# A change to a kernel

A Trainium2 kernel in raw Bass. Each change is traced through the code before it is run; then its result is given, and at the end why.

## The inputs

From the reference program:

~~~python
kernel_name = 'mk_gps_d1_gnn_r32_1caf4e'
~~~

The reference program's inputs, by name, type and shape:

~~~text
x: float32 [3125, 256]
src: int32 [50000]
dst: int32 [50000]
edge_attr_128: float32 [50000, 128]
L0_gnn_W_edge: float32 [128, 256]
L0_gnn_b_edge: float32 [256]
L0_gnn_W1: float32 [256, 256]
L0_gnn_b1: float32 [256]
L0_gnn_W2: float32 [256, 256]
L0_gnn_b2: float32 [256]
L0_gnn_eps: float32 []
L0_gnn_gamma: float32 [256]
L0_gnn_beta: float32 [256]
L0_mix_Wq: float32 [256, 256]
L0_mix_Wkv: float32 [512, 256]
L0_mix_Wproj: float32 [256, 256]
L0_mix_bproj: float32 [256]
L0_ffn_Wr: float32 [256, 8]
L0_ffn_br: float32 [8]
L0_ffn_ln_g: float32 [8, 256]
L0_ffn_ln_b: float32 [8, 256]
L0_ffn_W1: float32 [8, 256, 1024]
L0_ffn_b1: float32 [8, 1024]
L0_ffn_W2: float32 [8, 1024, 256]
L0_ffn_b2: float32 [8, 256]
~~~

## The kernel

This version passes the check below. Parts that the changes do not touch are left out, as marked.

~~~python
import concourse.bass as bass
from concourse import mybir
from contextlib import ExitStack
F32 = mybir.dt.float32
F32R = mybir.dt.float32r
I32 = mybir.dt.int32
ALU = mybir.AluOpType
ACT = mybir.ActivationFunctionType
AX = mybir.AxisListType
PE = mybir.EngineType.PE
DVE = mybir.EngineType.DVE
ACT_ENGINE = mybir.EngineType.Activation
POOL = mybir.EngineType.Pool
P = 128
NODES, DIM = 3125, 256
# ... lines 16 to 18 left out
HALVES = DIM // P
# ... lines 20 to 23 left out
GT = 6
GROUP = GT * P
GROUPS = -(-EDGES // GROUP)
TAIL = EDGES - (GROUPS - 1) * GROUP
PAIRS = GT // 2
# ... lines 29 to 59 left out
    def __init__(self, eng, sem, base=0):
        self.eng, self.sem, self.base, self.n = eng, sem, base, 0
# ... lines 62 to 65 left out
def build(nc, a, out):
    with ExitStack() as ctx:
        def sb(name, shape, dt=F32):
            return ctx.enter_context(nc.sbuf_tensor(name, shape, dt))
        def sem(name):
            return ctx.enter_context(nc.semaphore(name))
# ... lines 72 to 83 left out
        wts = sb("wts", [P, 10752])
        def view(t, lo, *dims):
            n = 1
            for d in dims:
                n *= d
            v = t[:, lo:lo + n]
            if len(dims) == 2:
                v = v.rearrange("p (a b) -> p a b", b=dims[1])
            if len(dims) == 3:
                v = v.rearrange("p (a b c) -> p a b c", b=dims[1], c=dims[2])
            return v
        ea = view(work, 0, 2, GT, EDGE_DIM)
        xg_work = view(work, 1536, 2, GT, DIM)
        xg = [xg_work[:, 0], xg_work[:, 1]]
        msg = view(work, 4608, 2, GT, DIM)
        onehot = view(work, 7680, 2, GT, P)
        table_stage = view(work, 1536, STAGES * CHUNK_TILES, DIM).rearrange("p (u t) d -> p u t d", u=STAGES)
        w_natural = view(work, 7168, 8, DIM)
        z1 = view(work, 0, 2, HALVES, COLS)
        y_cur = [view(work, o, HALVES, CHUNK_TILES * TILE) for o in (0, 1250, 5120, 6370, 7620)]
        ob = view(work, 6400, 2, 2 * CHUNK_TILES, P)
        oa = view(work, 0, 2, 2 * CHUNK_TILES, P)
        rt = view(work, 0, 6, TILES, EXPERTS)
        oh = work[:, 5120:5120 + 4 * CHUNK_TILES * LIST].rearrange("p (u s t c) -> p u s t c", u=2, s=2, t=CHUNK_TILES)
        tok = view(work, 0, TOKS, DIM)
        xeT = view(work, 1024, 2, HALVES, P)
        hid = view(work, 1536, 2, HIDDEN)
        ys = view(work, 3584, YS, DIM)
        raw = [wts[:, u * W_PIECE:(u + 1) * W_PIECE] for u in range(RAWS)]
        raw_hi = [nc.alloc_sbuf_tensor_at(f"raw_hi{u}", [P, W_PIECE], F32R, offset=wts_offset + 4 * (RAWS + u) * W_PIECE)
                  for u in range(RAWS)]
        raw_lo = [nc.alloc_sbuf_tensor_at(f"raw_lo{u}", [P, W_PIECE], F32R, offset=wts_offset + 4 * (2 * RAWS + u) * W_PIECE)
                  for u in range(RAWS)]
        bias = view(wts, 5376, 2, HIDDEN + DIM)
        wsplit = nc.alloc_sbuf_tensor_at("wsplit", [P, 2, 2 * W_COLS], F32R, offset=hT_offset)
        xeT_hi = nc.alloc_sbuf_tensor_at("xeT_hi", [P, 2, HALVES, P], F32R, offset=work_offset + 4 * 5120)
        xeT_lo = nc.alloc_sbuf_tensor_at("xeT_lo", [P, 2, HALVES, P], F32R, offset=work_offset + 4 * 5632)
        hidT_hi = nc.alloc_sbuf_tensor_at("hidT_hi", [P, HIDDEN // P, P], F32R, offset=work_offset + 4 * 6144)
        hidT_lo = nc.alloc_sbuf_tensor_at("hidT_lo", [P, HIDDEN // P, P], F32R, offset=work_offset + 4 * 7168)
        h_hi = nc.alloc_sbuf_tensor_at("h_hi", [P, 2, HALVES, COLS], F32R, offset=work_offset + 4 * 1792)
        h_lo = nc.alloc_sbuf_tensor_at("h_lo", [P, 2, HALVES, COLS], F32R, offset=work_offset + 4 * 3584)
        z_hi = nc.alloc_sbuf_tensor_at("z_hi", [P, 2, HALVES, COLS], F32R, offset=work_offset + 4 * 5376)
        z_lo = nc.alloc_sbuf_tensor_at("z_lo", [P, 2, HALVES, COLS], F32R, offset=work_offset + 4 * 7168)
        agg = view(wts, 5120, DIM)
        early = wts[:, 5376:]
        dst_i = early[0:GROUPS, 0:GROUP].bitcast(I32)
        dst_f = early[0:GROUPS, 768:768 + GROUP]
        rel = early[0:GROUPS, 1536:1536 + GROUP]
        src_i = early[0:GROUPS, 2304:2304 + GROUP].bitcast(I32)
        src_f = early[0:GROUPS, 3072:3072 + GROUP]
        span = early[0:GROUPS, 3840:3840 + GROUP]
        qn = view(early, 2304, HALVES, COLS)
        dinv = view(early, 3200, 2, HALVES, COLS)
        relT = sb("relT", [P, GROUPS, GT])
        srcT = sb("srcT", [P, GROUPS, GT], I32)
        idx_cur = sb("idx_cur", [P, GT], I32)
        base_row = sb("base_row", [1, P], I32)
        miss_i = sb("miss_i", [1, 1], I32)
        gstat = sb("gstat", [GROUPS, 4])
        w_edge = sb("w_edge", [P, DIM])
        eaT = sb("eaT", [P, 2, GT, P])
        w1 = sb("w1", [P, HALVES, DIM])
        w2_offset = next_offset()
        w2 = sb("w2", [P, HALVES, DIM])
        w1_hi = sb("w1_hi", [P, HALVES, DIM], F32R)
        w1_lo = sb("w1_lo", [P, HALVES, DIM], F32R)
        w2_hi = sb("w2_hi", [P, HALVES, DIM], F32R)
        w2_lo = nc.alloc_sbuf_tensor_at("w2_lo", [P, HALVES, DIM], F32R, offset=w2_offset)
        wqT = sb("wqT", [P, HALVES, DIM])
        wkvT = sb("wkvT", [P, HALVES, 2 * DIM])
        wpT = sb("wpT", [P, HALVES, DIM])
        wr = sb("wr", [P, HALVES, EXPERTS])
        turn_route = sb("turn_route", [P, HALVES * (P + EXPERTS)])
        wc = turn_route[:, P:P + HALVES * EXPERTS].rearrange("p (h e) -> p h e", h=HALVES)
        wc_rows = sb("wc_rows", [P, HALVES, 2 * XROWS - EXPERTS])
        xw = sb("xw", [XROWS, SPLIT * TILE])
        br = sb("br", [P, EXPERTS])
        b_edge = sb("b_edge", [P, DIM])
        cvec = sb("cvec", [P, 5, HALVES])
# ... lines 163 to 171 left out
        ident = sb("ident", [P, P])
# ... lines 173 to 206 left out
        banks = ctx.enter_context(nc.psum_tensor("banks", [P, 8 * 512], F32))
        bank = [banks[:, i * 512:(i + 1) * 512] for i in range(8)]
# ... lines 209 to 220 left out
        xw_T = sem("xw_T")
        xw_scaled = sem("xw_scaled")
        top_ready = sem("top_ready")
        top_T = sem("top_T")
        miss_known = sem("miss_known")
        small_in = sem("small_in")
        ids_in = sem("ids_in")
        pool_chain = sem("pool_chain")
        pool_passed = sem("pool_passed")
        consts_made = sem("consts_made")
        dve_chain = sem("dve_chain")
        var_ready = sem("var_ready")
        sd_ready = sem("sd_ready")
        ln_ready = sem("ln_ready")
        xn_ready = sem("xn_ready")
        rows_ready = sem("rows_ready")
        rows_stored = [sem(f"rows_stored{i}") for i in range(STAGES)]
        ids_memset = sem("ids_memset")
        rel_ready = sem("rel_ready")
        ids_T = sem("ids_T")
        tables_ready = sem("tables_ready")
        wT_ready = sem("wT_ready")
        wT_copied = sem("wT_copied")
        ea_in = [sem(f"ea_in{u}") for u in range(2)]
        idx_ready = sem("idx_ready")
        h_zero = sem("h_zero")
        xg_in = [[sem(f"xg_in{u}_{q}") for q in range(PAIRS)] for u in range(NB)]
        eaT_ps = sem("eaT_ps")
        eaT_ready = sem("eaT_ready")
        e_ready = sem("e_ready")
        sums_done = sem("sums_done")
        msg_ready = sem("msg_ready")
        onehot_ready = sem("onehot_ready")
        agg_ready = sem("agg_ready")
        agg_read = sem("agg_read")
        agg_copied = sem("agg_copied")
        agg_T = sem("agg_T")
        mx_h = sem("mx_h")
        mx_kv = sem("mx_kv")
        mx_kv_out = sem("mx_kv_out")
        mx_k = sem("mx_k")
        mx_q = sem("mx_q")
        mx_q_out = sem("mx_q_out")
        mx_qT = sem("mx_qT")
        mx_ctx = sem("mx_ctx")
        ctx_masked = sem("ctx_masked")
        attn_w_ps = sem("attn_w_ps")
        attn_w_copied = sem("attn_w_copied")
        den_ps = sem("den_ps")
        den_out = sem("den_out")
        den_inv = sem("den_inv")
        qn_ready = sem("qn_ready")
        ao_ps = sem("ao_ps")
        ao_ready = sem("ao_ready")
        pass_done = sem("pass_done")
        pass_tables = sem("pass_tables")
        pass_T = sem("pass_T")
        pass_begun = sem("pass_begun")
        edges_done = sem("edges_done")
        x_again = sem("x_again")
        w12_high = sem("w12_high")
        w12_low = sem("w12_low")
        h_high = sem("h_high")
        h_low = sem("h_low")
        z_low = sem("z_low")
        z1_ps = sem("z1_ps")
        z1_ready = sem("z1_ready")
        z2_ps = sem("z2_ps")
        z2_ready = sem("z2_ready")
        bn_sd = sem("bn_sd")
        bn_step = sem("bn_step")
        y_relu = sem("y_relu")
        y_sum = sem("y_sum")
# ... lines 294 to 347 left out
            v = nodes[:, :, c * CHUNK_TILES * TILE:(c + 1) * CHUNK_TILES * TILE]
            return v.rearrange("q h (p k) -> q h k p", k=CHUNK_TILES)
        def node_rows(dram, sbuf, c):
            d = dram[c * CHUNK_TILES * TILE:(c + 1) * CHUNK_TILES * TILE, :].rearrange("(p t) d -> p (t d)", p=TILE)
            sbuf = sbuf.rearrange("p t d -> p (t d)")
            return [(d[0:DMA_ROWS], sbuf[0:DMA_ROWS]), (d[DMA_ROWS:TILE], sbuf[DMA_ROWS:TILE])]
        def load_edges(sp, g, n, u, fresh):
            if not fresh:
                sp.wait_ge(eaT_ps, n - 1)
            rows = a["edge_attr_128"][bass.ds(g * GROUP, GROUP), :].rearrange("(p j) d -> p (j d)", j=GT)
            sp.dma_start(ea[:, u].rearrange("p j d -> p (j d)"), rows).then_inc(ea_in[u], 16)
        def load_tail(sp, n, u):
            sp.wait_ge(eaT_ps, n - 1)
            sp.dma_start(ea[0:TAIL, u, 0], a["edge_attr_128"][(GROUPS - 1) * GROUP:EDGES, :]).then_inc(ea_in[u], 16)
        def transpose_edges(pe, n, r, u, fresh=False, tiles=GT):
            pe.wait_ge(ea_in[u], 16 * (r + 1))
            if not fresh:
                pe.wait_ge(eaT_ready, n)
            for j in range(tiles):
                last = nc.tensor.transpose(bank[j // 3][:, (j % 3) * P:(j % 3 + 1) * P], ea[:, u, j], ident[:])
            return last
        def embed_edges(pe, n, u, fresh=False):
            pe.wait_ge(eaT_ready, n + 1)
            for q in range(PAIRS):
                if not fresh:
                    pe.wait_ge(sums_done, PAIRS * (n - 1) + q + 1)
                b = bank[2 + q]
                for k in range(2):
                    last = nc.tensor.matmul(b[:, k * DIM:(k + 1) * DIM], eaT[:, u, 2 * q + k], w_edge[:],
                                            start=True, stop=True)
                last.then_inc(e_ready, 1)
        def embed_tail(pe, n, u):
            pe.wait_ge(eaT_ready, n + 1)
            pe.wait_ge(sums_done, PAIRS * n)
            nc.tensor.matmul(bank[2][:, 0:DIM], eaT[:, u, 0], w_edge[:], start=True, stop=True).then_inc(e_ready, PAIRS)
        def aggregate_tail(pe, n, u):
            pe.wait_ge(agg_copied, n)
            pe.wait_ge(agg_read, n)
            pe.wait_ge(onehot_ready, n + 1)
            pe.wait_ge(msg_ready, PAIRS * (n + 1))
            nc.tensor.matmul(bank[5][:, 0:DIM], onehot[:, u, 0], msg[:, u, 0], start=True, stop=True).then_inc(agg_ready, 1)
# ... lines 389 to 395 stand in the diff
                    pe.wait_ge(msg_ready, PAIRS * n + j // 2 + 1)
                last = nc.tensor.matmul(bank[5][:, 0:DIM], onehot[:, u, j], msg[:, u, j], start=(j == 0), stop=(j == GT - 1))
            last.then_inc(agg_ready, 1)
        def turn_window(pe, n):
            pe.wait_ge(agg_copied, n + 1)
            pe.wait_ge(agg_read, n)
            for h in range(HALVES):
                last = nc.tensor.transpose(bank[5][:, DIM + h * P:DIM + (h + 1) * P], agg[:, h * P:(h + 1) * P], ident[:])
            last.then_inc(agg_T, 1)
        def copy_window(act, n):
            act.wait_ge(agg_ready, n + 1)
            act.wait_ge(agg_T, n)
            nc.scalar.copy(agg, bank[5][:, 0:DIM]).then_inc(agg_copied, 1)
        def copy_edges(act, n, u, fresh, alone=0):
            act.wait_ge(eaT_ps, n + 1)
            if not fresh:
                act.wait_ge(e_ready, PAIRS * (n - 1 + alone))
            nc.scalar.copy(eaT[:, u].rearrange("p (b k) c -> p b (k c)", b=2), eaT_out).then_inc(eaT_ready, 1)
        def copy_tail(act, n, u):
            act.wait_ge(eaT_ps, n + 1)
            act.wait_ge(e_ready, PAIRS * (n - 1))
            nc.scalar.copy(eaT[:, u, 0], eaT_out[:, 0, 0:P]).then_inc(eaT_ready, 1)
        def relu_tail(act, n, u):
            act.wait_ge(sums_done, PAIRS * (n + 1))
            nc.scalar.activation(msg[:, u, 0], msg[:, u, 0], ACT.Relu).then_inc(msg_ready, PAIRS)
        def relu_messages(act, n, u):
            for q in range(PAIRS):
                act.wait_ge(sums_done, PAIRS * n + q + 1)
                nc.scalar.activation(msg[:, u, 2 * q:2 * q + 2], msg[:, u, 2 * q:2 * q + 2], ACT.Relu
                                     ).then_inc(msg_ready, 1)
        def mark_window(dve, g, u):
            nc.vector.tensor_tensor(onehot[:, u], iota_f[:].unsqueeze(1).to_broadcast([P, GT, P]),
                                    relT[:, bass.ds(g, 1)].rearrange("p a j -> p (a j)").unsqueeze(2).to_broadcast([P, GT, P]),
                                    ALU.is_equal).then_inc(onehot_ready, 1)
        def mark_from_psum(dve, g, u):
            dve.wait_ge(mx_ctx, g // 2)
            nc.vector.tensor_tensor(onehot[:, u], numbers.unsqueeze(1).to_broadcast([P, GT, P]),
                                    relT[:, g].unsqueeze(2).to_broadcast([P, GT, P]), ALU.is_equal).then_inc(onehot_ready, 1)
        def mark_tail(dve, u):
            nc.vector.tensor_scalar(onehot[:, u, 0], iota_f[:], relT[:, GROUPS - 1, 0:1], None, ALU.is_equal
                                    ).then_inc(onehot_ready, 1)
        def add_tail(dve, n, r, b, u):
            dve.wait_ge(e_ready, PAIRS * (n + 1))
            dve.wait_ge(xg_in[b][0], 32 * r + 16)
            nc.vector.tensor_tensor(msg[:, u, 0], bank[2][:, 0:DIM], xg[b][:, 0], ALU.add).then_inc(sums_done, PAIRS)
        def add_nodes(dve, n, r, b, u):
            for q in range(PAIRS):
                dve.wait_ge(e_ready, PAIRS * n + q + 1)
                dve.wait_ge(xg_in[b][q], 32 * (r + 1))
                nc.vector.tensor_tensor(msg[:, u, 2 * q:2 * q + 2],
                                        bank[2 + q][:].rearrange("p (k c) -> p k c", k=2),
                                        xg[b][:, 2 * q:2 * q + 2], ALU.add).then_inc(sums_done, 1)
        def add_window(dve, n, start, mixed, fresh=False):
            dve.wait_ge(agg_T, n + 1)
            if not fresh:
                dve.wait_ge(agg_read, n)
            dve.wait_ge(mx_h, mixed)
            w = hT[:, :, bass.ds(start, WINDOW)]
            nc.vector.tensor_tensor(w, bank[5][:, DIM:2 * DIM].rearrange("p (h c) -> p h c", h=HALVES),
                                    w, ALU.add).then_inc(agg_read, 1)
        def mixed_by(n):
            return min(TILES, n // 2 + 1)
        def rounds_of(b):
            return len(range(b, GROUPS, NB))
        def raw_piece(i):
            e, q = i // W_PIECES, i % W_PIECES
            first = HALVES * HIDDEN // W_PIECE
            if q < first:
                k, c = q * W_PIECE // HIDDEN, q * W_PIECE % HIDDEN
                return a["L0_ffn_W1"][e][k * P:(k + 1) * P, c:c + W_PIECE], raw[i % RAWS]
            rows = W_PIECE // DIM * P
            return (a["L0_ffn_W2"][e][(q - first) * rows:(q - first + 1) * rows, :].rearrange("(c p) d -> p c d", p=P),
                    raw[i % RAWS].rearrange("p (c d) -> p c d", d=DIM))
        def load_raw(sp, i):
            if i >= RAWS:
                sp.wait_ge(raw_low, i - RAWS + 1)
            d, s = raw_piece(i)
            sp.dma_start(s, d).then_inc(raw_in[i % RAWS], 16)
        def store_split(sp, i):
            e, lo = i // W_PIECES, i % W_PIECES * W_PIECE
            sp.wait_ge(raw_low, i + 1)
            sp.dma_start(split_table[e, :, lo:lo + W_PIECE], raw_hi[i % RAWS][:].bitcast(F32)).then_inc(split_stored[i % RAWS], 16)
            sp.dma_start(split_table[e, :, W_COLS + lo:W_COLS + lo + W_PIECE], raw_lo[i % RAWS][:].bitcast(F32)).then_inc(split_stored[i % RAWS], 16)
        def round_high(act, i):
            act.wait_ge(raw_in[i % RAWS], 16 * (i // RAWS + 1))
            if i >= RAWS:
                act.wait_ge(split_stored[i % RAWS], 32 * (i // RAWS))
            nc.scalar.copy(raw_hi[i % RAWS][:], raw[i % RAWS]).then_inc(raw_high, 1)
        def round_low(dve, i):
            dve.wait_ge(raw_high, i + 1)
            if i >= RAWS:
                dve.wait_ge(split_stored[i % RAWS], 32 * (i // RAWS))
            nc.vector.tensor_tensor(raw_lo[i % RAWS][:], raw[i % RAWS], raw_hi[i % RAWS][:].bitcast(F32), ALU.subtract
                                    ).then_inc(raw_low, 1)
# ... lines 490 to 609 left out
        def _(pool):
# ... lines 611 to 615 left out
            step(nc.gpsimd.memset(ident[:], 0.0))
            nc.gpsimd.affine_select(out=ident[:], in_=ident[:], compare_op=ALU.not_equal, fill=1.0, base=0,
# ... lines 618 to 621 left out
            nc.gpsimd.tensor_copy(turn_route[:, 0:P], ident[:]).then_inc(consts_made, 1)
            nc.gpsimd.tensor_copy(turn_route[:, P + HALVES * EXPERTS:], ident[:]).then_inc(consts_made, 1)
# ... lines 624 to 637 left out
            for n in range(GROUPS):
                rows, tiles = (P, GT) if n < GROUPS - 1 else (TAIL, 1)
                if n >= NB:
                    pool.wait_ge(sums_done, PAIRS * (n - NB + 1))
# ... lines 642 to 647 left out
            with pool.If(again > 0):
                with pool.Fori(0, WINDOWS) as w:
                    with pool.Fori(0, GROUPS) as g:
                        m = w * GROUPS + g
                        pool.wait_ge(sums_done, PAIRS * (m + GROUPS))
                        for q in range(PAIRS):
# ... lines 654 to 658 left out
                        for j in range(GT):
# ... lines 660 to 713 left out
        def _(pe):
# ... lines 715 to 718 left out
            def x_transpose(c):
                pe.wait_ge(xn_ready, CHUNK_TILES * (c + 1))
                pe.wait_ge(xT_copied, 3 * c)
                for k in range(CHUNK_TILES):
                    for h in range(HALVES):
                        o = ((k % 2) * HALVES + h) * TILE
                        last = nc.tensor.transpose(bank[k // 2][:, o:o + TILE],
                                                   xs[0:TILE, c * CHUNK_TILES + k, h * P:(h + 1) * P], ident[0:TILE, 0:TILE])
# ... lines 727 to 745 left out
            nc.tensor.transpose(bank[6][0:1, 0:GROUPS], gstat[:, 0:1], ident[0:GROUPS, 0:GROUPS])
            for j in range(GT):
                nc.tensor.transpose(bank[4][:, j * GROUPS:(j + 1) * GROUPS], rel[:, j:GROUP:GT], ident[0:GROUPS, 0:GROUPS])
            nc.tensor.transpose(bank[4][:, GT * GROUPS:(GT + 1) * GROUPS], rel[:, 0:P], ident[0:GROUPS, 0:GROUPS])
            for j in range(GT):
                nc.tensor.transpose(bank[5][:, j * GROUPS:(j + 1) * GROUPS], src_f[:, j:GROUP:GT], ident[0:GROUPS, 0:GROUPS])
            nc.tensor.transpose(bank[5][:, GT * GROUPS:(GT + 1) * GROUPS], src_f[:, 0:P], ident[0:GROUPS, 0:GROUPS]).then_inc(ids_T, 1)
# ... lines 753 to 759 left out
            for rb in range(8):
                for k in range(HALVES):
# ... lines 762 to 767 left out
                    last = nc.tensor.transpose(o, w_natural[:, rb, k * P:(k + 1) * P], ident[:])
# ... lines 769 to 773 left out
            def transpose_group(n):
                transpose_edges(pe, n, n // 2, n % 2, n == 0, GT if n < GROUPS - 1 else 1).then_inc(eaT_ps, 1)
# ... lines 776 to 800 left out
            def context_transpose():
                pe.wait_ge(ctx_masked, 4)
                pe.wait_ge(mx_qT, TILES)
                for h in range(HALVES):
                    last = nc.tensor.transpose(bank[6][:, h * P:(h + 1) * P], ctx_m[:, h], ident[:])
                last.then_inc(attn_w_ps, 1)
            def attn_weights():
                pe.wait_ge(attn_w_copied, 1)
                for h in range(HALVES):
                    last = nc.tensor.matmul(bank[7][:, h * DIM:(h + 1) * DIM], ctxT[:, h], wpT[:, h], start=True, stop=True)
                last.then_inc(attn_w_ps, 1)
            def attn_den(c):
                if c == 0:
                    pe.wait_ge(attn_w_copied, 2)
                    pe.wait_ge(mx_qT, TILES)
                if c >= 1:
                    pe.wait_ge(den_out, 2 * c)
                if c >= 2:
                    pe.wait_ge(ao_ready, 2 * c - 2)
                for h in range(HALVES):
                    last = nc.tensor.matmul(bank[6 + h][:, 0:COLS], ksum_m[:, h], qT[:, h, c * COLS:(c + 1) * COLS],
                                            start=True, stop=True)
                last.then_inc(den_ps, 1)
            def attn_out(c):
                pe.wait_ge(qn_ready, c + 1)
                pe.wait_ge(den_out, 2 * min(c + 2, COL_CHUNKS))
                if c >= 1:
                    pe.wait_ge(ao_ready, 2 * c)
                for o in range(HALVES):
                    for h in range(HALVES):
                        last = nc.tensor.matmul(bank[6 + o][:, 0:COLS], attn_w[:, h, o * P:(o + 1) * P], qn[:, h],
                                                start=(h == 0), stop=(h == 1))
                    last.then_inc(ao_ps, 1)
            pe.wait_ge(xT_copied, 3 * CHUNKS)
            transpose_group(0)
# ... lines 836 to 843 stand in the diff
                    embed_edges(pe, n, n % 2, n == 0)
                else:
                    embed_tail(pe, n, n % 2)
                if n == 0:
                    pe.wait_ge(top_ready, 1)
# ... lines 849 to 854 stand in the diff
                    if n % 2 == 0:
                        mix_kv(n // 2)
                    else:
                        mix_q(n // 2)
                        mix_context(n // 2)
                if n == 2 * TILES:
                    context_transpose()
                if n >= DEN0 and (n - DEN0) % 2 == 0 and (n - DEN0) // 2 < COL_CHUNKS:
                    attn_den((n - DEN0) // 2)
                if n >= DEN0 + 3 and (n - DEN0 - 3) % 2 == 0:
                    attn_out((n - DEN0 - 3) // 2)
            turn_window(pe, GROUPS - 2)
            aggregate_tail(pe, GROUPS - 1, (GROUPS - 1) % 2)
            turn_window(pe, GROUPS - 1)
            again = pe.value_load(miss_i[0:1, 0:1], min_val=0, max_val=1)
            with pe.If(again > 0):
                pe.wait_ge(pass_tables, 3)
                for j in range(GT):
                    nc.tensor.transpose(bank[4][:, j * GROUPS:(j + 1) * GROUPS], rel[:, j:GROUP:GT], ident[0:GROUPS, 0:GROUPS])
                nc.tensor.transpose(bank[4][:, GT * GROUPS:(GT + 1) * GROUPS], rel[:, 0:P], ident[0:GROUPS, 0:GROUPS]).then_inc(pass_T, 1)
                pe.wait_ge(pass_done, 1)
                with pe.Fori(0, WINDOWS) as w:
                    with pe.Fori(0, GROUPS) as g:
                        n = (w + 1) * GROUPS + g
                        transpose_edges(pe, n, n - GROUPS + GROUPS // 2, 0).then_inc(eaT_ps, 1)
                        embed_edges(pe, n, 0)
                        aggregate(pe, n, 0)
                        turn_window(pe, n)
            with pe.Else():
                pe.nop()
            pe.wait_ge(edges_done, 1)
            def mlp1_first():
                for o in range(HALVES):
                    for k in range(HALVES):
                        last = nc.tensor.matmul(bank[o][:, 0:COLS], w1[:, k, o * P:(o + 1) * P], hT[:, k, 0:COLS],
                                                start=(k == 0), stop=(k == 1))
                    last.then_inc(z1_ps, 1)
            def mlp1(c, u):
                pe.wait_ge(w12_low, 2)
                pe.wait_ge(h_low, c)
                for o in range(HALVES):
                    pe.wait_ge(z1_ready, 2 * (c - 1) + o + 1)
                    for k in range(HALVES):
                        for m, (w, h) in enumerate(((w1_hi, h_hi), (w1_lo, h_hi), (w1_hi, h_lo))):
                            last = nc.tensor.matmul(bank[o][:, 0:COLS], w[:, k, o * P:(o + 1) * P], h[:, u, k],
                                                    start=(k == 0 and m == 0), stop=(k == 1 and m == 2))
                    last.then_inc(z1_ps, 1)
            def mlp2(c, u):
                pe.wait_ge(w12_low, 2)
                for o in range(HALVES):
                    if c >= 1:
                        pe.wait_ge(z2_ready, 2 * (c - 1) + o + 1)
                    for k in range(HALVES):
                        pe.wait_ge(z_low, 2 * c + k + 1)
                        for m, (w, z) in enumerate(((w2_hi, z_hi), (w2_lo, z_hi), (w2_hi, z_lo))):
                            last = nc.tensor.matmul(bank[2 + o][:, 0:COLS], w[:, k, o * P:(o + 1) * P], z[:, u, k],
                                                    start=(k == 0 and m == 0), stop=(k == 1 and m == 2))
                    last.then_inc(z2_ps, 1)
            mlp1_first()
            for c in range(1, COL_CHUNKS):
                mlp1(c, c % 2)
                mlp2(c - 1, (c - 1) % 2)
                if c == 2:
                    attn_out(COL_CHUNKS - 1)
            mlp2(COL_CHUNKS - 1, (COL_CHUNKS - 1) % 2)
            for k in range(SPLIT):
                last = nc.tensor.transpose(bank[7][0:TILE, k * XROWS:(k + 1) * XROWS], xw[:, k * TILE:(k + 1) * TILE],
                                           ident[0:XROWS, 0:XROWS])
# ... lines 923 to 964 left out
            def slot_transpose(j, u, r, fresh):
# ... lines 966 to 968 left out
                for k in range(HALVES):
                    last = nc.tensor.transpose(bank[0][:, k * P:(k + 1) * P], tok[:, u, k * P:(k + 1) * P], ident[:])
# ... lines 971 to 985 left out
            def slot_hidden_transpose(j, u, fresh):
                for c in range(2):
# ... lines 988 to 990 left out
                    for k in range(4):
                        last = nc.tensor.transpose(bank[3 + c][:, k * P:(k + 1) * P],
                                                   hid[:, u, (4 * c + k) * P:(4 * c + k + 1) * P], ident[:])
# ... lines 994 to 1045 left out
        def _(act):
# ... lines 1047 to 1061 left out
            def copy_xT(c):
                act.wait_ge(xT_ps, c + 1)
                for b, m in enumerate((2, 2, 1)):
                    t = c * CHUNK_TILES + 2 * b
                    nc.scalar.copy(qT[:, :, t * TILE:(t + m) * TILE].rearrange("p h (m c) -> p h m c", m=m),
# ... lines 1067 to 1075 left out
            nc.scalar.copy(wqT[:], bank[3][:].rearrange("p (k c) -> p k c", k=2)).then_inc(wT_copied, 1)
            for k in range(2):
                nc.scalar.copy(wkvT[:, k], bank[4 + k][:]).then_inc(wT_copied, 1)
            nc.scalar.copy(wpT[:], bank[6][:].rearrange("p (k c) -> p k c", k=2)).then_inc(wT_copied, 1)
# ... lines 1080 to 1083 left out
            def mix_kv(t):
# ... lines 1085 to 1090 left out
                nc.scalar.copy(v_t[0:TILE, :, 0:P], bank[6][0:TILE, DIM:2 * DIM].rearrange("p (h c) -> p h c", h=HALVES)
# ... lines 1092 to 1098 left out
            def copy_context():
                act.wait_ge(attn_w_ps, 1)
                nc.scalar.copy(ctxT[:], bank[6][:, 0:HALVES * P].rearrange("p (h c) -> p h c", h=HALVES)
                               ).then_inc(attn_w_copied, 1)
            def copy_attn_w():
                act.wait_ge(attn_w_ps, 2)
                nc.scalar.copy(attn_w[:], bank[7][:].rearrange("p (h c) -> p h c", h=2)).then_inc(attn_w_copied, 1)
            def attn_den(c):
                act.wait_ge(den_ps, c + 1)
                if c >= 2:
                    act.wait_ge(qn_ready, c - 1)
                for h in range(HALVES):
                    nc.scalar.activation(dinv[:, c % 2, h], bank[6 + h][:, 0:COLS],
                                         ACT.Identity, bias=tiny[:]).then_inc(den_out, 1)
            def attn_bias(c):
                for o in range(HALVES):
                    act.wait_ge(ao_ps, 2 * c + o + 1)
                    nc.scalar.activation(qT[:, o, c * COLS:(c + 1) * COLS], bank[6 + o][:, 0:COLS], ACT.Identity,
                                         bias=cvec[:, BPROJ, o:o + 1]).then_inc(ao_ready, 1)
            def copy_group(n):
                if n < GROUPS - 1:
                    copy_edges(act, n, n % 2, n < 2)
                else:
                    copy_tail(act, n, n % 2)
            copy_group(0)
            act.wait_ge(xw_done, CHUNKS)
            nc.scalar.copy(xw[:], bank[7][0:XROWS, 0:SPLIT * TILE]).then_inc(xw_copied, 1)
            for n in range(GROUPS):
                if n + 1 < GROUPS:
                    copy_group(n + 1)
                if 1 <= n <= 2 * TILES:
                    if n % 2 == 1:
                        mix_kv(n // 2)
                    else:
                        mix_q(n // 2 - 1)
                if n == DEN0:
                    copy_attn_w()
                if n > DEN0 and (n - DEN0 - 1) % 2 == 0 and (n - DEN0 - 1) // 2 < COL_CHUNKS:
# ... lines 1137 to 1148 stand in the diff
                if n >= 2:
                    round_high(act, n - 2)
                if n == 4:
                    act.wait_ge(weights_in, WEIGHT_DMAS * 16)
                    nc.scalar.copy(w1_hi[:], w1[:]).then_inc(w12_high, 1)
                if n == 6:
                    nc.scalar.copy(w2_hi[:], w2[:]).then_inc(w12_high, 1)
            copy_window(act, GROUPS - 1)
            again = act.value_load(miss_i[0:1, 0:1], min_val=0, max_val=1)
            with act.If(again > 0):
                with act.Fori(0, WINDOWS) as w:
                    with act.Fori(0, GROUPS) as g:
                        n = (w + 1) * GROUPS + g
                        copy_edges(act, n, 0, False, 1)
                        relu_messages(act, n, 0)
                        copy_window(act, n)
            with act.Else():
                act.nop()
            def high_h(c, u):
                if c == 1:
                    act.wait_ge(edges_done, 1)
                if c >= 3:
                    act.wait_ge(z1_ps, 2 * (c - 2) + 2)
                nc.scalar.copy(h_hi[:, u], hT[:, :, c * COLS:(c + 1) * COLS]).then_inc(h_high, 1)
            def mlp1(c, u):
                for o in range(HALVES):
                    act.wait_ge(z1_ps, 2 * c + o + 1)
                    if c >= 2:
                        act.wait_ge(z_low, 2 * (c - 2) + o + 1)
                    nc.scalar.activation(z1[:, u, o], bank[o][:, 0:COLS], ACT.Relu, bias=cvec[:, B1, o:o + 1]
                                         ).then_inc(z1_ready, 1)
            def mlp2(c):
                for o in range(HALVES):
                    act.wait_ge(z2_ps, 2 * c + o + 1)
                    nc.scalar.activation(hT[:, o, c * COLS:(c + 1) * COLS], bank[2 + o][:, 0:COLS], ACT.Identity,
                                         bias=cvec[:, B2, o:o + 1]).then_inc(z2_ready, 1)
            high_h(1, 1)
            mlp1(0, 0)
            for c in range(1, COL_CHUNKS):
                if c + 1 < COL_CHUNKS:
                    high_h(c + 1, (c + 1) % 2)
                mlp1(c, c % 2)
                mlp2(c - 1)
                if c == 2:
                    attn_bias(COL_CHUNKS - 1)
            mlp2(COL_CHUNKS - 1)
            act.wait_ge(bn_step, 1)
            nc.scalar.activation(bns[:, 1], bns[:, 0], ACT.Sqrt).then_inc(bn_sd, 1)
            act.wait_ge(bn_step, 2)
            for c in range(CHUNKS):
                for o in range(HALVES):
# ... lines 1200 to 1235 left out
            def slot_copy(j, fresh):
                for c in range(2):
# ... lines 1238 to 1240 left out
                    nc.scalar.copy(hidT_hi[:, 4 * c:4 * c + 4], bank[3 + c][:].rearrange("p (k c) -> p k c", k=4)
                                   ).then_inc(hidT_high, 1)
            def slot_high(j, u, fresh):
# ... lines 1244 to 1246 left out
                nc.scalar.copy(xeT_hi[:, u], xeT[:, u]).then_inc(xe_hi, 1)
# ... lines 1248 to 1279 left out
        def _(dve):
# ... lines 1281 to 1332 left out
            tail = slice((GT + 1) * GROUPS - 1, (GT + 1) * GROUPS)
            nc.vector.tensor_copy(srcT[:], bank[5][:, 0:GT * GROUPS].rearrange("p (j g) -> p g j", j=GT)
                                  ).then_inc(tables_ready, 1)
            nc.vector.tensor_copy(relT[:], bank[4][:, 0:GT * GROUPS].rearrange("p (j g) -> p g j", j=GT)
# ... lines 1337 to 1356 left out
            def mix_h(t):
                if t >= 2:
                    dve.wait_ge(agg_read, 2 * t - 3)
# ... lines 1360 to 1371 left out
                nc.vector.scalar_tensor_tensor(out=k_t[0:TILE], in0=ek[0:TILE], scalar=1.0, in1=bank[6][0:TILE, 0:DIM],
                                               op0=ALU.min, op1=ALU.add).then_inc(mx_k, 1)
            def mix_q(t):
                dve.wait_ge(mx_q_out, 2 * t + 2)
                nc.vector.scalar_tensor_tensor(out=qT[:, :, t * TILE:(t + 1) * TILE], in0=eq[:], scalar=1.0, in1=by_half(bank[6]),
                                               op0=ALU.min, op1=ALU.add).then_inc(mx_qT, 1)
            def mask_context():
                dve.wait_ge(mx_ctx, TILES)
                for h in range(HALVES):
                    c = bank[7][:, h * (P + 2):h * (P + 2) + P + 1]
                    nc.vector.tensor_tensor(ctx_m[:, h], c[:, 0:P], blocks[:], ALU.mult).then_inc(ctx_masked, 1)
                    nc.vector.tensor_scalar(ksum_m[:, h], blocks[:], c[:, P:P + 1], None, ALU.mult
                                            ).then_inc(ctx_masked, 1)
            def attn_inverse(c, k):
                n = COLS // 2
                d = dinv[:, c % 2, k // 2, k % 2 * n:(k % 2 + 1) * n]
                dve.wait_ge(den_out, 2 * c + 2)
                nc.vector.reciprocal(d, d).then_inc(den_inv, 1)
            def attn_norm(c):
                dve.wait_ge(den_inv, PIECES * (c + 1))
                if c >= 1:
                    dve.wait_ge(ao_ps, 2 * c)
                nc.vector.scalar_tensor_tensor(out=qn, in0=dinv[:, c % 2], scalar=1e6,
                                               in1=qT[:, :, c * COLS:(c + 1) * COLS],
                                               op0=ALU.min, op1=ALU.mult).then_inc(qn_ready, 1)
            def windows_from(g):
                return nc.values_load_multi_w_load_instructions(base_row[0:1, g:g + GT], engines=(DVE,), min_val=0,
                                                                max_val=NODES - 1)[1]
            dve.wait_ge(h_zero, 1)
            h_group(0)
            for n in range(GROUPS):
                if n + 1 < GROUPS:
# ... lines 1404 to 1411 stand in the diff
                elif n < 2 or n > 2 * TILES:
                    mark_window(dve, n, n % 2)
                else:
                    if n == 2:
                        dve.wait_ge(mx_ctx, 1)
                        step(nc.vector.tensor_copy(numbers, iota_f[:]))
                    mark_from_psum(dve, n, n % 2)
                if n % 2 == 1 and n < 2 * TILES:
                    mix_k(n // 2)
                if n == 2 * TILES:
                    mask_context()
                c, late = (n - DEN0 - 1) // 2, (n - DEN0 - 1) % 2
                if 0 <= c < COL_CHUNKS and not last:
                    attn_inverse(c, 2 * late)
                if last:
# ... lines 1427 to 1432 stand in the diff
                    starts = windows_from(n - 1)
                if n >= 3:
                    round_low(dve, n - 3)
                if n == 5:
                    dve.wait_ge(w12_high, 1)
                    nc.vector.tensor_tensor(w1_lo[:], w1[:], w1_hi[:].bitcast(F32), ALU.subtract).then_inc(w12_low, 1)
                if n == 7:
                    dve.wait_ge(w12_high, 2)
                    nc.vector.tensor_tensor(w2_lo[:], w2[:], w2_hi[:].bitcast(F32), ALU.subtract).then_inc(w12_low, 1)
                if 0 <= c < COL_CHUNKS and not last:
                    attn_inverse(c, 2 * late + 1)
                    if late:
                        attn_norm(c)
            for n in range(GROUPS - 2, GROUPS):
                add_window(dve, n, starts[n % GT], TILES)
            round_low(dve, SPLITS - 1)
            again = dve.value_load(miss_i[0:1, 0:1], min_val=0, max_val=1)
            with dve.If(again > 0):
                nc.vector.tensor_scalar(rel, rel, float(WINDOW), None, ALU.is_ge).then_inc(pass_tables, 1)
                dve.wait_ge(pass_tables, 1)
                nc.vector.scalar_tensor_tensor(out=rel, in0=dst_f, scalar=float(4 * FAR), in1=rel,
                                               op0=ALU.add, op1=ALU.mult).then_inc(pass_tables, 1)
                dve.wait_ge(pass_tables, 2)
                nc.vector.tensor_scalar(rel, rel, float(4 * FAR), None, ALU.subtract).then_inc(pass_tables, 1)
                dve.wait_ge(pass_tables, 3)
                dve.wait_ge(pass_T, 1)
                nc.vector.tensor_copy(relT[:, 0:GROUPS - 1],
                                      bank[4][:, 0:GT * GROUPS].rearrange("p (j g) -> p g j", j=GT)[:, 0:GROUPS - 1]
                                      ).then_inc(pass_tables, 1)
                nc.vector.memset(relT[:, GROUPS - 1], -4.0 * FAR).then_inc(pass_tables, 1)
                dve.wait_ge(pass_tables, 5)
                nc.vector.tensor_copy(relT[:, GROUPS - 1, 0:1], bank[4][:, (GT + 1) * GROUPS - 1:(GT + 1) * GROUPS]
                                      ).then_inc(pass_done, 1)
                with dve.Fori(0, WINDOWS) as w:
                    dve.wait_ge(pass_done, w + 1)
                    dve.sem_inc(pass_begun, 1)
                    with dve.Fori(0, GROUPS) as g:
# ... lines 1470 to 1472 left out
                        add_window(dve, n, w * WINDOW, TILES)
                    nc.vector.tensor_scalar(relT[:], relT[:], float(WINDOW), None, ALU.subtract).then_inc(pass_done, 1)
                dve.wait_ge(agg_read, (WINDOWS + 1) * GROUPS)
            with dve.Else():
                dve.nop()
            dve.wait_ge(agg_read, GROUPS)
# ... lines 1479 to 1731 left out
~~~

## The check

Each version is built for the chip and then run in the instruction-level simulator with its race detector on. The run must end, and the outputs must be finite and agree with the reference within bounds. A version can fail by a data race, a semaphore race, a deadlock, NaN or inf, wrong values, a read of memory that it has not written, or a refusal by the build. The simulator fills memory that was never written with NaN and refuses most reads of bytes that still belong to an earlier tile. The race detector takes semaphore waits and drains, with what follows from them, as order. Queue order serves between TensorE's matmuls and transposes, except in the row-tile case below; on another engine it does not order a compute instruction's write after an earlier compute instruction's read, whatever the distance. It also counts as data races, when nothing orders them, two engines on one PSUM bank and 32-partition quadrant, reads included; two matmuls from different row tiles of one tiling mode into one bank and quadrant; and two Pool instructions in which different Q7 cores both read or both write the same 16 partitions, the cores being counted from each operand's start partition. A wait on an engine's compute instruction covers its earlier compute instructions. Most reads of SBUF or PSUM bytes last written under another tensor's name are refused, padding included.

## Change 1, to the kernel above

~~~diff
--- before.py
+++ after.py
@@ -389,7 +389,6 @@
         def aggregate(pe, n, u, fresh=False):
             if not fresh:
                 pe.wait_ge(agg_copied, n)
-                pe.wait_ge(agg_read, n)
             pe.wait_ge(onehot_ready, n + 1)
             for j in range(GT):
                 if j % 2 == 0:
@@ -836,8 +835,6 @@
             x_route(4)
             pe.wait_ge(wT_copied, 4)
             for n in range(GROUPS):
-                if n >= 2:
-                    turn_window(pe, n - 2)
                 if n + 1 < GROUPS:
                     transpose_group(n + 1)
                 if n < GROUPS - 1:
@@ -849,6 +846,8 @@
                     nc.tensor.transpose(bank[6][0:1, 0:GROUPS], gstat[:, 1:2], ident[0:GROUPS, 0:GROUPS]).then_inc(top_T, 1)
                 if n == DEN0:
                     attn_weights()
+                if n >= 2:
+                    turn_window(pe, n - 2)
                 if n >= 1:
                     aggregate(pe, n - 1, (n - 1) % 2, n == 1)
                 if n < 2 * TILES:
@@ -1137,12 +1136,12 @@
                     attn_den((n - DEN0 - 1) // 2)
                 if n >= DEN0 + 4 and (n - DEN0 - 4) % 2 == 0:
                     attn_bias((n - DEN0 - 4) // 2)
-                if n >= 1:
-                    copy_window(act, n - 1)
                 if n < GROUPS - 1:
                     relu_messages(act, n, n % 2)
                 else:
                     relu_tail(act, n, n % 2)
+                if n >= 1:
+                    copy_window(act, n - 1)
                 if n == 2 * TILES:
                     act.wait_ge(consts_in, CONST_DMAS * 16)
                     copy_context()
@@ -1404,8 +1403,6 @@
                     h_group(n + 1)
                 last = n == GROUPS - 1
                 if n >= 2:
-                    add_window(dve, n - 2, starts[(n - 2) % GT], mixed_by(n + 1), n == 2)
-                if n >= 2:
                     dve.wait_ge(agg_ready, n - 1)
                 if last:
                     mark_tail(dve, n % 2)
@@ -1427,6 +1424,8 @@
                     add_tail(dve, n, n // NB, n % NB, n % 2)
                 else:
                     add_nodes(dve, n, n // NB, n % NB, n % 2)
+                if n >= 2:
+                    add_window(dve, n - 2, starts[(n - 2) % GT], mixed_by(n + 1), n == 2)
                 if n % 2 == 0 and 2 <= n <= 2 * TILES:
                     mix_q(n // 2 - 1)
                 if n >= 1 and (n - 1) % GT == 0:
~~~

### Trace

1. Hunks in order.
 - `aggregate` loses `pe.wait_ge(agg_read, n)` (PE, bank 5 columns 0:256, semaphore `agg_read`).
 - The PE loop moves `turn_window(pe, n - 2)` from the head of the trip to just before `aggregate(pe, n - 1, ...)` (bank 5 columns 256:512, `agg`, `agg_T`).
 - The ACT loop moves `copy_window(act, n - 1)` behind `relu_messages`/`relu_tail` (bank 5 read, `agg` write, `agg_copied`).
 - The DVE loop moves `add_window(dve, n - 2, ...)` behind `add_nodes`/`add_tail` (bank 5 read, `hT`, `agg_read`). The `agg_ready` wait stays in place.

2. Does the new order close a cycle? PE trip n first needs `agg_copied` n-1 in `turn_window(n-2)`. ACT gives that at the end of trip n-1, from `copy_window(n-2)`. That copy waits `agg_ready` n-1 and `agg_T` n-2, both from PE trip n-1. `turn_window(n-2)` also waits `agg_read` n-2, given by DVE trip n-1 in `add_window(n-3)`, which needs `agg_T` n-2 from PE trip n-1. Everything points back to an earlier trip.

3. Does the ACT move stall messages? `relu_messages(n)` waits `sums_done`, from DVE `add_nodes(n)`, which waits `e_ready` from `embed_edges` in PE trip n, ahead of the turn. ACT's later `copy_window(n-1)` waits `agg_ready` n from `aggregate(n-1)`, whose messages were made in ACT trip n-1. It is reachable.

4. DVE's own waits: `mix_h(t)` waits `agg_read` 2t-3. If it runs for t=(n+1)//2 inside `h_group(n + 1)`, the bound is at most n-2. The `add_window` calls of earlier trips, 0 to n-3, supply n-2. The body of `h_group` is left out, but its place ahead of `add_window(n-2)` is the same as before. `windows_from(n - 1)` still follows `add_window`, so `starts` keeps its value: at n=7 window 5 uses the old list, then the list is replaced.

5. SBUF `agg`: `copy_window(n-1)` rewrites it only after `act.wait_ge(agg_T, n-1)`, the end of `turn_window(n-2)`. `onehot`: `mark_window`/`mark_from_psum` for slot n%2 still follow `dve.wait_ge(agg_ready, n - 1)`, the end of `aggregate(n-2)`. Both are ordered.

6. Bank 5 is shared by columns: `aggregate` writes `bank[5][:, 0:DIM]`, and `add_window` reads `bank[5][:, DIM:2 * DIM]`, both over 128 partitions. The Trainium skill's PSUM page says that PE and VectorE on one bank and quadrant at once collide, even at disjoint columns. What now keeps `add_window(n-2)` and `aggregate(n-1)` apart?

7. Run n=2. PE: `turn_window(0)` waits `agg_copied` 1 and `agg_read` 0, transposes into bank 5 and sets `agg_T`=1. Then `aggregate(1)` waits `agg_copied` 1, `onehot_ready` 2, `msg_ready` 4, 5, 6. DVE: `add_window(0, fresh)` waits `agg_T` 1 and `mx_h`, then reads bank 5. The onehot count 2 comes from `mark_window(1)` in DVE trip 1; messages 4 to 6 come from ACT after `add_nodes(1)`, also trip 1; `agg_copied` 1 comes from ACT trip 1. None follows the DVE read of trip 2. The deleted wait would have been `agg_read` >= 1, exactly that read.

8. Could the reverse order hold, with the read after the matmuls? Before `add_window(0)`, DVE trip 2 waits `agg_ready` 1, which is `aggregate(0)`; `aggregate(1)` gives 2. `add_nodes(2)` waits `e_ready` 7 to 9 from `embed_edges(2)`, issued before `aggregate(1)`. `agg_T` 1 covers only the turn ahead of it. So neither direction is ordered.

9. Middle trip n=20: `aggregate(19)` waits `agg_copied` 19, `onehot_ready` 20 and `msg_ready` 58 to 60; `add_window(18)` waits `agg_T` 19 and `agg_read` 18. The same gap opens. `turn_window(19)` one trip later does wait `agg_read` 19, so the transposed columns are not overwritten early; the fault is the bank overlap.

10. A second pair: ACT `copy_window(n-1)` needs `agg_ready` n and `agg_T` n-1, neither of which follows `add_window(n-2)` any more. ACT and DVE reads of bank 5 may overlap, a conflict by the check too. At the tail, `aggregate_tail` keeps its `agg_read` wait, so only the regular trips are exposed. The guarded `again` loop is serial up to `turn_window`, and `aggregate` there also lacks the wait on the previous read.

11. Ranking: no cycle in the printed lines; data and column contents keep their guards. The first fault met is the unordered pair at n=2, PE writing bank 5 in `aggregate(1)` against DVE reading it in `add_window(0)`. It is structural, and the now adjacent turn and matmuls make overlap likely as well. The forecast is a PSUM bank race.

Verdict before the run: it fails with a data race (chance of passing: 3 in 100).

### Result

The version failed with a data race.

~~~text
PsumBankConflict: PSUM bank conflict (core 0): DVE READ(banks) and the earlier PE WRITE(banks) both use PSUM bank 5, partitions 0-31, and nothing orders them: the earlier instruction is PE instruction #184 and engine DVE is only synchronized with PE instructions through #178.
Prior Instruction I-2729 :  PE Matmult out=[dt.float32@banks_set+2560:[[4096, 128], [1, 256]]] in=[dt.float32@work_set+7424:[[9216, 128], [1, 256]], dt.float32@work_set+9088:[[9216, 128], [1, 128]]] start_tensor_calc=False stop_tensor_calc=True tile_size=(128, 128) tile_position=(0, 0)  update:S[agg_ready]++1
Current Instruction I-9821 : DVE TensorTensor out=[dt.float32@hT_set:R[DVE_tmp_9824][[6528, 128], [3264, 2], [1, 128]]] in=[dt.float32@banks_set+2816:[[4096, 128], [1, 256]], dt.float32@hT_set:R[DVE_tmp_9824][[6528, 128], [3264, 2], [1, 128]]] op=AluOpType.add  update:S[agg_read]++1
~~~

## Trying a fix

Steps 6 to 8 found it: DVE's `add_window(0)` reads bank 5 (`banks_set+2816`) while `aggregate(1)` writes `banks_set+2560`; the writer is PE #184, DVE is synchronized through #178. PE must wait for the read again; inside `aggregate` this also cures step 10.

~~~diff
--- before.py
+++ after.py
@@ -390,4 +390,5 @@
             if not fresh:
                 pe.wait_ge(agg_copied, n)
+                pe.wait_ge(agg_read, n)
             pe.wait_ge(onehot_ready, n + 1)
             for j in range(GT):
~~~

`aggregate(n-1)` now follows `add_window(n-2)`, and ACT's `copy_window(n-1)` follows both through `agg_ready`. No cycle shows: that read needs `turn_window(n-2)` and `embed_edges(n)`, both issued earlier in PE trip n. All the moved calls stay moved. The remaining risk is an order in left-out `h_group` or mixing lines that relied on the old positions; the printed waits make it small. Chance of passing: 92 in 100.

The patched version passed the check.

The pass confirms that the deleted wait was enough: all moved calls keep their new places. The patch cures the fault at the cost of one line of the change, so `aggregate(n-1)` can no longer overlap `add_window(n-2)`. The reverse order, DVE waiting `agg_ready` n before that read, would be another place, but ACT's read in `copy_window(n-1)` and that DVE read would then also need an order between them, such as an `agg_read` wait; it was not run. The patched version was not run on a chip.

## Why change 1 failed

The rule, from the check and the message, is that two engines on one PSUM bank and 32-partition quadrant need an order, even at disjoint columns. In the first kernel `pe.wait_ge(agg_read, n)` in `aggregate` gave it, by holding the matmuls until DVE had read the previous window. The Trainium skill's PSUM page reports this collision, as measured on trn2, as error 1004, with colliding readers mostly getting wrong data, so a chip is exposed whenever the two overlap.

The trace in hindsight. The forecast was right. Step 7 decided it, with step 8 closing the reverse order. Step 10's remark on the `again` loop is literally true, but the left-out DVE lines there probably order the read through `onehot_ready` and `sums_done`. The second pair of step 10, `copy_window(n-1)` against `add_window(n-2)`, was never reported in the failing run: the check stopped first. In the patched version it is ordered through `agg_ready`. That version has every wait of the failing one and one more, and it ran to the end, which bears out step 2 on the absence of a cycle.

To carry over. When a wait between two engines' accesses to one PSUM bank and 32-partition quadrant is dropped, check that other waits or drains still order the two accesses, in one direction or the other. This holds whatever their columns, and for two reads as well.
